# A change to a kernel

A Trainium2 kernel in raw Bass. Each change is traced through the code before it is run; then its result is given, and at the end why.

## The inputs

From the reference program:

~~~python
kernel_name = 'mk_hybrid_d1_jaxref_r4_18c4ee'
~~~

The reference program's inputs, by name, type and shape:

~~~text
L0_attn_a_x: float32 [16, 512, 256]
L0_attn_a_Wq: float32 [256, 256]
L0_attn_a_Wk: float32 [256, 256]
L0_attn_a_Wv: float32 [256, 256]
L0_attn_a_Wo: float32 [256, 256]
L0_attn_b_Wq: float32 [256, 256]
L0_attn_b_bq: float32 [256]
L0_attn_b_Wk: float32 [256, 256]
L0_attn_b_bk: float32 [256]
L0_attn_b_Wv: float32 [256, 256]
L0_attn_b_bv: float32 [256]
L0_attn_b_Wf: float32 [16, 256]
L0_attn_b_bf: float32 [16]
L0_attn_b_Wo: float32 [256, 256]
L0_attn_b_bo: float32 [256]
L0_ffn_router_w: float32 [64, 256]
L0_ffn_w_gate: float32 [64, 256, 192]
L0_ffn_w_up: float32 [64, 256, 192]
L0_ffn_w_down: float32 [64, 192, 256]
L0_ffn_ws_gate_up: float32 [256, 384]
L0_ffn_ws_down: float32 [192, 256]
~~~

## The kernel

This version passes the check below. Parts that the changes do not touch are left out, as marked.

~~~python
import numpy as np
def wait(eng, sem, value):
    if not isinstance(value, int) or value > 0:
        eng.wait_ge(sem, value)
def passed_by(eng, passed):
    eng.sem_inc(passed, 1)
def walk(eng, total, trip, look_back, stages):
    deepest = max(lag for lag, _ in stages)
    lead = trip * -(-(deepest + look_back) // trip)
    def step(s, k, peeled):
        for lag, stage in stages:
            if not peeled or 0 <= s - lag < total:
                stage(s - lag, (k - lag) % trip)
# ... lines 14 to 22 left out
def attention_project(nc, dram, x_in, wq, wk, wv, const, ahead):
# ... lines 24 to 28 left out
    P, D, H, DK = 128, 256, 16, 16
    TPB, TRIP = 4, 8
    S = TPB * P
    SEQS = 16
    TILES = SEQS * TPB
    HALF = DK // 2
    with ExitStack() as ctx:
        def sb(name, shape, dt=fp32):
            return ctx.enter_context(nc.sbuf_tensor("a1_" + name, shape, dt))
        def pb(name, shape, dt=fp32):
            return ctx.enter_context(nc.psum_tensor("a1_" + name, shape, dt))
        def sem(name):
            return nc.alloc_semaphore("a1_" + name)
# ... lines 42 to 44 left out
        ident = const["ident_sb"]
# ... lines 46 to 61 left out
        parts = sb("parts", [P, 2, 3, 4, S], bf16)
# ... lines 63 to 66 left out
        const_in, w_turned, w_copied, setup = sem("const_in"), sem("w_turned"), sem("w_copied"), sem("setup")
# ... lines 68 to 77 left out
        def _(sp):
# ... lines 79 to 87 left out
            def store_v(n, k):
                if k % TPB == TPB - 1:
                    sp.wait_ge(v_copied, n + 1)
                    first = (n - TPB + 1) * P
# ... lines 92 to 104 left out
        def _(pool):
# ... lines 106 to 114 left out
            def split(n, k):
                j, u = k % TPB, k % 2
                pool.wait_ge(mid_done, n + 1)
                nc.gpsimd.tensor_tensor(parts[:, k // TPB, 2, :, j * P:(j + 1) * P], rest[:, u, :].rearrange("p (g t) -> p g t", g=4), parts[:, k // TPB, 1, :, j * P:(j + 1) * P],
                                        ALU.subtract).then_inc(low_done, 1)
            def rotated(n, k):
# ... lines 121 to 123 left out
                nc.gpsimd.tensor_tensor(qk[:, u, :], rot_cos[:, u, :], rot_sin[:, u, :], ALU.add).then_inc(qk_done, 1)
            walk(pool, TILES, TRIP, TRIP, [(0, inverse_deviation), (4, rotated), (7, split)])
        @block.vector
        def _(dve):
            for i in range(6):
                dve.wait_ge(w_turned, i + 1)
                for c in range(2):
                    dst = w_qk[:, c, i * P:(i + 1) * P] if i < 4 else w_v[:, c, (i - 4) * P:(i - 3) * P]
                    last = nc.vector.tensor_copy(dst, ps_t[i % 2][:, c, :])
                last.then_inc(w_copied, 1)
# ... lines 134 to 141 left out
            def normalise(n, k):
# ... lines 143 to 145 left out
                nc.vector.tensor_scalar(xn[:, j, :], xt[:, k, :], mean_var[:, j, 0:1], rstd[:, j],
                                        ALU.subtract, ALU.mult).then_inc(xn_done, 1)
            def rotate(n, k):
# ... lines 149 to 153 left out
                heads = ps_qk[u][:].rearrange("p (h d) -> p h d", d=DK)
# ... lines 155 to 162 left out
            def remainder(n, k):
# ... lines 164 to 166 left out
                nc.vector.tensor_tensor(rest[:, u, :].rearrange("p (g t) -> p g t", g=4), ps_t[u][:], parts[:, k // TPB, 0, :, j * P:(j + 1) * P],
                                        ALU.subtract).then_inc(rest_done, 1)
            walk(dve, TILES, TRIP, TRIP, [(0, statistics), (4, rotate), (6, remainder), (1, normalise)])
        @block.scalar
        def _(act):
            for held, source in ahead:
                act.dma_start(held, source).then_inc(ahead_loaded, 16)
            def evacuate_x(n, k):
# ... lines 175 to 177 left out
                nc.scalar.activation(xnT[:, u], ps_x[:], ACT.Copy).then_inc(xnT_done, 1)
            def evacuate_v(n, k):
# ... lines 180 to 183 left out
                nc.scalar.activation(v[:, k // TPB, j, :], ps_v[u][:], ACT.Copy).then_inc(v_copied, 1)
            def high(n, k):
# ... lines 186 to 189 left out
                nc.scalar.activation(parts[:, k // TPB, 0, :, j * P:(j + 1) * P], ps_t[u][:], ACT.Copy).then_inc(high_done, 1)
            def middle(n, k):
                j, u = k % TPB, k % 2
                act.wait_ge(rest_done, n + 1)
                nc.scalar.activation(parts[:, k // TPB, 1, :, j * P:(j + 1) * P], rest[:, u, :].rearrange("p (g t) -> p g t", g=4), ACT.Copy).then_inc(mid_done, 1)
            walk(act, TILES, TRIP, TRIP, [(7, middle), (2, evacuate_x), (3, evacuate_v), (5, high)])
            act.wait_ge(ahead_loaded, 16 * len(ahead))
        @block.tensor
        def _(pe):
            pe.wait_ge(const_in, 16 * 6)
            for i in range(6):
                wait(pe, w_copied, i - 1)
                for c in range(2):
                    last = nc.tensor.transpose(ps_t[i % 2][:, c, :], w_rows[:, i, c * P:(c + 1) * P], ident[:])
                last.then_inc(w_turned, 1)
            pe.wait_ge(w_copied, 6)
            def turn_x(n, k):
# ... lines 207 to 209 left out
                for c in range(2):
                    last = nc.tensor.transpose(ps_x[:, c, :], xn[:, j, c * P:(c + 1) * P], ident[:])
                last.then_inc(x_turned, 1)
            def project(n, k):
# ... lines 214 to 218 left out
                last.then_inc(qk_projected, 1)
                wait(pe, v_copied, n - 1)
                for c in range(2):
                    last = nc.tensor.matmul(ps_v[u][:], xnT[:, u, c, :], w_v[:, c, :], start=c == 0, stop=c == 1)
                last.then_inc(v_projected, 1)
            def turn_qk(n, k):
                j, u = k % TPB, k % 2
                pe.wait_ge(qk_done, n + 1)
                wait(pe, rest_done, n - 1)
                for g in range(4):
                    last = nc.tensor.transpose(ps_t[u][:, g, :], qk[:, u, g * P:(g + 1) * P], ident[:])
                last.then_inc(qk_turned, 1)
            walk(pe, TILES, TRIP, TRIP, [(2, turn_x), (3, project), (5, turn_qk)])
def attention_mix(nc, dram, x_in, x_out, const):
    import concourse.bass as bass
    from concourse import mybir
    from contextlib import ExitStack
    fp32, bf16 = mybir.dt.float32, mybir.dt.bfloat16
# ... lines 237 to 252 stand in the diff
        def pb(name, shape, dt=fp32):
            return ctx.enter_context(nc.psum_tensor("a2_" + name, shape, dt))
        def sem(name):
            return nc.alloc_semaphore("a2_" + name)
        woT = sb("woT", [P, 2, D])
        ident, wo_rows = const["ident_sb"], const["wo_rows"]
        qs = [sb(f"qs{u}", [P, H, S], bf16) for u in range(2)]
        ks = [sb(f"ks{u}", [P, H, S], bf16) for u in range(2)]
# ... lines 261 to 383 stand in the diff
        def _(pe):
# ... lines 385 to 556 stand in the diff
    fp32, bf16 = mybir.dt.float32, mybir.dt.bfloat16
    ALU, ACT, AX = mybir.AluOpType, mybir.ActivationFunctionType, mybir.AxisListType
    P, D, T, E, SF, CAP = 128, 256, 8192, 64, 192, 128
    SR = SF - P
    TILES, TPR = T // P, 4
    ROUNDS, S = TILES // TPR, TPR * P
    XB, RB, HELD = 3, 4, 4
    XT = 10
    MARK = -1e30
    GROUP = 4
    GROUPS = E // GROUP
    slots, slots_f = const["slots"], const["slots_f"]
    L_NORM, L_LOGITS, L_GATE = 1, 2, 3
    EARLY = ROUNDS // 2
    COUNTED = ROUNDS + L_GATE
    ASSIGN = [COUNTED + k // 2 for k in range(GROUPS)]
    def shared_at(r):
        return 2 * r + 2 if r < EARLY else r + EARLY + 2
    STEPS = shared_at(ROUNDS - 1) + 3
    with ExitStack() as ctx:
        def sb(name, shape, dt=fp32):
            return ctx.enter_context(nc.sbuf_tensor(f"{tag}f_" + name, shape, dt))
        def pb(name, shape, dt=fp32):
            return ctx.enter_context(nc.psum_tensor(f"{tag}f_" + name, shape, dt))
        def sem(name):
            return nc.alloc_semaphore(f"{tag}f_" + name)
        w_gu, w_d = const["ws_gate_up_sb"], const["ws_down_sb"]
        ident, rw_rows, spare_row = const["ident_sb"], const["rw_rows"], const["spare_row_sb"]
# ... lines 585 to 598 left out
        row = sb("row", [P, RB, TPR, D + E])
        x_turned = sb("x_turned", [P, 2, XT * S])
# ... lines 601 to 605 left out
        total = sb("total", [P, 2, TPR, 1])
# ... lines 607 to 610 left out
        count = sb("count", [P, E])
        number = sb("number", [P, E])
        empty = sb("empty", [P, E])
        act_g = sb("act_g", [P, 2, 2, S])
        hT = sb("hT", [P, 2, 2, S])
        xr = sb("xr", [P, 2, TPR, D])
        xo = sb("xo", [P, 2, TPR, D])
        ps_x = pb("ps_x", [P, 2, 2 * P])
        ps_l = pb("ps_l", [P, TPR * P])
        ps_c = pb("ps_c", [P, TPR * P])
        ps_h = [pb(f"ps_h{i}", [P, S]) for i in range(3)]
        ps_d = [pb(f"ps_d{q}", [P, 2, D]) for q in range(2)]
        setup, w_turned, w_copied, pad_stored = (sem(n) for n in ("setup", "w_turned", "w_copied", "pad_stored"))
        x_loaded = [sem(f"x_loaded{k}") for k in range(XB)]
        xr_loaded = [sem(f"xr_loaded{k}") for k in range(2)]
        row_stored = [sem(f"row_stored{k}") for k in range(RB)]
        stored = [sem(f"stored{k}") for k in range(2)]
        (stats_done, mv_done, ve_done, rstd_done, xn_done, x_was_turned, x_kept, logits_ready, top8_done, logit_done, exp_done, chosen_done,
# ... lines 629 to 634 left out
        gated, silu_done, h_done, down_done, down_copied, added = (sem(n) for n in (
# ... lines 636 to 646 left out
        def _(sp):
# ... lines 648 to 650 left out
            def load_residual(r):
                wait(sp, stored[r % 2], 16 * (r // 2))
                sp.dma_start(xr[:, r % 2], rounds_of(x_in, r)).then_inc(xr_loaded[r % 2], 16)
            def store_rows(s):
                sp.wait_ge(gate_done, s + 1)
                sp.dma_start(rounds_of(dram["rows"], s), row[:, s % RB]).then_inc(row_stored[s % RB], 16)
            def store(r):
                sp.wait_ge(added, 2 * (r + 1))
                sp.dma_start(rounds_of(x_out, r), xo[:, r % 2]).then_inc(stored[r % 2], 16)
# ... lines 660 to 662 left out
            sp.dma_start(dram["rows"][T:T + P, :], zeros[:]).then_inc(pad_stored, 16)
# ... lines 664 to 676 left out
        def _(pool):
# ... lines 678 to 701 left out
            def add(r):
                pool.wait_ge(xr_loaded[r % 2], 16 * (r // 2 + 1))
                for q in range(2):
                    half = xo[:, r % 2, 2 * q:2 * q + 2, :]
# ... lines 706 to 709 left out
        def _(dve):
# ... lines 711 to 727 left out
            def normalise(s):
# ... lines 729 to 742 left out
            def shift(s):
# ... lines 744 to 764 left out
            def reach(k):
                dve.wait_ge(counted, 1)
                heads = slice(GROUP * k, GROUP * (k + 1))
# ... lines 768 to 792 left out
        def _(act):
            def keep(q):
                def stage(s):
                    act.wait_ge(x_was_turned, 2 * s + q + 1)
                    wait(act, gated, 3 * (s - XT + 1))
                    first = (TPR * (s % XT) + 2 * q) * P
                    nc.scalar.activation(x_turned[:, :, first:first + 2 * P], ps_x[:], ACT.Copy).then_inc(x_kept, 1)
# ... lines 800 to 830 left out
                def stage(s):
                    pe.wait_ge(xn_done, TPR * s + 2 * q + 2)
                    wait(pe, x_kept, 2 * s + q)
                    for t in range(2):
                        for c in range(2):
                            last = nc.tensor.transpose(ps_x[:, c, t * P:(t + 1) * P], row[:, s % RB, 2 * q + t, c * P:(c + 1) * P], ident[:])
                    last.then_inc(x_was_turned, 1)
# ... lines 838 to 914 left out
    P, D, T, E, F = 128, 256, 8192, 64, 192
    PAIRS, C = E // 2, 2
# ... lines 917 to 919 left out
    slots, slots_f = const["slots"], const["slots_f"]
    L_SAME, L_TURN, L_GU, L_TURN_H, L_DOWN, L_SCATTER = 2, 3, 4, 5, 6, 7
    with ExitStack() as ctx:
        def sb(name, shape, dt=fp32):
            return ctx.enter_context(nc.sbuf_tensor(f"{tag}e_" + name, shape, dt))
        def pb(name, shape, dt=fp32):
            return ctx.enter_context(nc.psum_tensor(f"{tag}e_" + name, shape, dt))
        def sem(name):
            return nc.alloc_semaphore(f"{tag}e_" + name)
        ident, spare_row = const["ident_sb"], const["spare_row_sb"]
# ... lines 930 to 1034 left out
                def stage(i):
                    act.wait_ge(h_ready, 2 * i + j + 1)
                    wait(act, h_done, 2 * (i - 2) + j + 1)
                    nc.scalar.activation(act_g[:, i % 2, j, :], ps_h[j][:, 0, :], ACT.Silu).then_inc(silu_done, 1)
# ... lines 1039 to 1064 left out
                def stage(i):
                    e = 2 * i + j
                    dve.wait_ge(silu_done, e + 1)
                    wait(dve, h_turned, i - 1)
                    nc.vector.scalar_tensor_tensor(h[:, i % 2, j, :], act_g[:, i % 2, j, :], xg[:, i % XB, j, D + e:D + e + 1], ps_h[j][:, 1, :],
                                                   ALU.mult, ALU.mult).then_inc(h_done, 1)
# ... lines 1071 to 1081 left out
    ALU, ACT, AX = mybir.AluOpType, mybir.ActivationFunctionType, mybir.AxisListType
    P, D, H, DK, B = 128, 256, 16, 16, 8
# ... lines 1084 to 1086 left out
    VW = 2 * DK
# ... lines 1088 to 1092 left out
    L_NORM, L_TURN, L_VF, L_LOGS, L_FEED, L_PHI, L_UPTO, L_EXPAND, L_S, L_PV, L_OUT, L_ADD = 1, 2, 3, 4, 6, 7, 8, 10, 11, 12, 13, 14
# ... lines 1094 to 1096 left out
        def sb(name, shape, dt=fp32):
            return ctx.enter_context(nc.sbuf_tensor("b_" + name, shape, dt))
        def pb(name, shape, dt=fp32):
            return ctx.enter_context(nc.psum_tensor("b_" + name, shape, dt))
        def sem(name):
            return nc.alloc_semaphore("b_" + name)
# ... lines 1103 to 1107 left out
        ident = const["ident_sb"]
# ... lines 1109 to 1144 left out
        spread = sb("spread", [P, 2, H, STEPS, COLS])
        weight = sb("weight", [P, 2, H, P])
        o_sb = sb("o_sb", [P, 2, 4 * P])
        den = sb("den", [P, 2, H])
        att = sb("att", [P, 2, D])
        attT = sb("attT", [P, 2, 2, P])
        xo = sb("xo", [P, B, D])
        ps_p = pb("ps_p", [P, SG * P])
        ps_a = pb("ps_a", [P, SG * P])
        ps_s = [pb(f"ps_s{u}", [P, HALVES, PAIR * P]) for u in range(ROWS)]
        ps_o = pb("ps_o", [P, 4, P])
        ps_w = pb("ps_w", [P, 4, P])
        setup, masks_done, w_turned, w_copied = (sem(n) for n in ("setup", "masks_done", "w_turned", "w_copied"))
        x_loaded = [sem(f"x_loaded{k}") for k in range(HOLD)]
        stored = [sem(f"stored{k}") for k in range(B)]
# ... lines 1160 to 1179 left out
            def store(n):
                sp.wait_ge(added, n + 1)
                sp.dma_start(group_rows(x_out, n), xo[:, n % B, :]).then_inc(stored[n % B], 16)
# ... lines 1183 to 1353 left out
            def copy_output(n):
                act.wait_ge(o_ready, n + 1)
                wait(act, o_turned, n - 1)
                nc.scalar.activation(o_sb[:, n % 2, :], ps_o[:].rearrange("p i a -> p (i a)"), ACT.Identity, bias=den_eps[:]).then_inc(o_copied, 1)
            def copy_att(n):
                act.wait_ge(att_turned, n + 1)
                wait(act, out_ready, n - 1)
                nc.scalar.activation(attT[:, n % 2], ps_w[:, 0:2, :], ACT.Copy).then_inc(attT_done, 1)
# ... lines 1362 to 1416 left out
            def mix_values(n):
                pe.wait_ge(weight_done, ROWS * (n + 1))
                wait(pe, o_copied, n)
                for i in range(4):
                    for j in range(4):
                        h = 4 * i + j
                        last = nc.tensor.matmul(ps_o[VW * j:VW * (j + 1), i, :], v_aug[:, n % VB, h, :], weight[:, n % 2, place(h), :], start=True, stop=True)
                last.then_inc(o_ready, 1)
# ... lines 1425 to 1430 left out
            def turn_att(n):
                pe.wait_ge(att_done, n + 1)
                for c in range(2):
                    last = nc.tensor.transpose(ps_w[:, c, :], att[:, n % 2, c * P:(c + 1) * P], ident[:])
                last.then_inc(att_turned, 1)
# ... lines 1436 to 1447 left out
    P, D, E, SF, STEPS = 128, 256, 64, 192, 16
    held, ahead = {}, []
# ... lines 1450 to 1474 left out
    for name, parts in (("b_vf", "vf"), ("b_o", "o")):
        tile, at = hold(name, [P, sum(a["L0_attn_b_b" + m].shape[0] for m in parts)]), 0
# ... lines 1477 to 1488 left out
    P, D, T, E, SEQS, S = 128, 256, 8192, 64, 16, 512
# ... lines 1490 to 1492 left out
    split = {"parts": scratch("parts", (SEQS, 12, P, S), bf16), "v": scratch("v", (T, D))}
# ... lines 1494 to 1506 left out
        held, ahead = held_constants(nc, ctx, a)
# ... lines 1508 to 1519 left out
    P, S, DK, T = 128, 512, 16, 8192
# ... lines 1521 to 1525 left out
    step, col = p // 8, p % 8
# ... lines 1527 to 1555 left out
~~~

## The check

Each version is built for the chip and then run in the instruction-level simulator with its race detector on. The run must end, and the outputs must be finite and agree with the reference within bounds. A version can fail by a data race, a semaphore race, a deadlock, NaN or inf, wrong values, a read of memory that it has not written, or a refusal by the build. The simulator fills memory that was never written with NaN and refuses most reads of bytes that still belong to an earlier tile.

## Change 1, to the kernel above

~~~diff
--- before.py
+++ after.py
@@ -237,16 +237,33 @@
     ALU, ACT, AX = mybir.AluOpType, mybir.ActivationFunctionType, mybir.AxisListType
     P, D, H, DK, S = 128, 256, 16, 16, 512
     SEQS, QT = 16, S // P
-    PERIOD = 2 * H
+    PAIRS = H // 2
+    PERIOD = 2 * PAIRS
+    TOTAL = SEQS * PAIRS
+    HALF = H // 2
+    VW = 2 * DK
     Q_PARTS = (0, 0, 1, 1, 0, 2)
     K_PARTS = (0, 1, 0, 1, 2, 0)
-    SLOTS = len(Q_PARTS)
-    K_MAX = SLOTS * DK
-    K_ALL = K_MAX + 2
-    HALF = H // 2
-    VW = 2 * DK
-    L_TURN, L_MSPLIT, L_S, L_PV, L_OCOPY, L_OTURN, L_ONORM = 1, 2, 12, 17, 18, 19, 20
-    L_ATT = L_ONORM + 1
+    MAX_SLOTS = 3
+    ROW = ((0, 16, 32, 48, 64, 80), (64, 80, 96, 0, 16, 32))
+    SHIFT_ROW = (96, 48)
+    K_ALL = (98, 112)
+    L_TURN, L_S, L_MIX, L_OCOPY, L_OTURN = 1, 6, 8, 9, 10
+    L_ATT, L_OUT, L_STORE = (10, 12), (11, 13), 14
+    def turns_in_order(order, total):
+        at, n = {}, 0
+        for s in range(total):
+            for name, lag, every, phase in order:
+                if 0 <= s - lag < TOTAL and (s - lag) % every == phase:
+                    at[name, s] = n
+                    n += 1
+        return at
+    M_RING, S_RING = 2, 3
+    M_ORDER = [("max0", 0, 1, 0), ("max1", 0, 1, 0), ("shift", L_TURN, 4, 3), ("output", L_OTURN, 2, 1), ("max2", 0, 1, 0), ("max3", 0, 1, 0),
+               ("out0", L_OUT[0], PAIRS, PAIRS - 1), ("out1", L_OUT[1], PAIRS, PAIRS - 1)]
+    S_ORDER = [(f"score{i}", L_S, 1, 0) for i in range(8)] + [(f"att{q}", L_ATT[q], PAIRS, PAIRS - 1) for q in range(2)]
+    M_AT, S_AT = turns_in_order(M_ORDER, TOTAL + 16), turns_in_order(S_ORDER, TOTAL + 16)
+    M_PERIOD, S_PERIOD = 2 * (4 * PAIRS + 2 + PAIRS // 2 + 2), 2 * (8 * PAIRS + 2)
     with ExitStack() as ctx:
         def sb(name, shape, dt=fp32):
             return ctx.enter_context(nc.sbuf_tensor("a2_" + name, shape, dt))
@@ -261,123 +278,168 @@
         vs = sb("vs", [P, QT, D])
         va = [sb(f"va{u}", [P, QT, H * VW]) for u in range(2)]
         xr = [sb(f"xr{u}", [P, QT, D]) for u in range(2)]
-        row_max = sb("row_max", [P, 2, QT, H])
-        m_parts = sb("m_parts", [HALF, 2, 2, S], bf16)
+        row_max = sb("row_max", [P, 2, QT, 2, 4])
+        high = sb("high", [P, QT, 2, 4], bf16)
+        high_low = sb("high_low", [P, QT, 2, 2, 4])
+        m_parts = sb("m_parts", [2 * HALF, 2, S], bf16)
         probs = sb("probs", [P, 2, 4, QT, S])
         o_sb = sb("o_sb", [P, 2, S])
         rden = sb("rden", [P, 2, QT, 4])
         att = sb("att", [P, 2, QT, D])
         attT = sb("attT", [P, 2, 4, P])
         xo = sb("xo", [P, 2, 2, D])
-        ps_m = [pb(f"ps_m{u}", [P, S]) for u in range(2)]
-        ps_s = [pb(f"ps_s{u}", [P, 2, S]) for u in range(2)]
+        ps_m = [pb(f"ps_m{u}", [P, 2, S]) for u in range(M_RING)]
+        ps_s = [pb(f"ps_s{u}", [P, S]) for u in range(S_RING)]
         ps_o = pb("ps_o", [P, S])
-        ps_w = pb("ps_w", [P, 4, P])
-        w_turned, w_copied, ones_set = sem("w_turned"), sem("w_copied"), sem("ones_set")
+        w_turned, w_copied = sem("w_turned"), sem("w_copied")
+        rows_set = [sem(f"rows_set{u}") for u in range(2)]
         va_zeroed, va_ones = sem("va_zeroed"), sem("va_ones")
-        qk_loaded = [[sem(f"qk_loaded{u}{f}") for f in range(2)] for u in range(2)]
+        first_loaded = [[sem(f"first_loaded{u}{f}") for f in range(2)] for u in range(2)]
+        rest_loaded = [[sem(f"rest_loaded{u}{f}") for f in range(2)] for u in range(2)]
         v_loaded, va_done, pool_passed = sem("v_loaded"), sem("va_done"), sem("pool_passed")
         xr_loaded = [sem(f"xr_loaded{u}") for u in range(2)]
         m_loaded = [sem(f"m_loaded{f}") for f in range(2)]
-        max_ready, max_done, m_turned, m_high, m_low = (sem(n) for n in ("max_ready", "max_done", "m_turned", "m_high", "m_low"))
-        s_ready, exp_done, pv_done, o_copied, o_turned, rden_done, o_normed = (sem(n) for n in (
-            "s_ready", "exp_done", "pv_done", "o_copied", "o_turned", "rden_done", "o_normed"))
-        att_turned, attT_done, projected, added = (sem(n) for n in ("att_turned", "attT_done", "projected", "added"))
+        m_filled, m_drained, s_filled, s_drained = sem("m_filled"), sem("m_drained"), sem("s_filled"), sem("s_drained")
+        high_set, high_wide, low_set = sem("high_set"), sem("high_wide"), sem("low_set")
+        pv_done, o_copied, rden_done = sem("pv_done"), sem("o_copied"), sem("rden_done")
         stored = [sem(f"stored{q}") for q in range(2)]
         block = ctx.enter_context(nc.Block())
-        class Head:
+        class Pair:
             def __init__(self, base, k):
                 self.base, self.k = base, k
-                self.h, self.u = k % H, k // H % 2
-            def count(self, per_period, extra):
-                return self.base * per_period + extra
-        def uses(step, first, period=PERIOD):
-            n = -((first - step.k) // period)
-            n = step.base * (PERIOD // period) + n
-            return min(max(0, n), SEQS * H // period) if isinstance(n, int) else n
-        def walk_heads(eng, stages):
+                self.p, self.u = k % PAIRS, k // PAIRS % 2
+            def count(self, per_pair, extra):
+                return self.base * PERIOD * per_pair + self.k * per_pair + extra
+            def ahead(self, pairs):
+                return Pair(self.base, self.k + pairs)
+        def turn_of(table, per_period, name, step):
+            if isinstance(step.base, int):
+                return table.get((name, PERIOD * step.base + step.k), -1)
+            first = table[name, PERIOD + step.k]
+            assert table[name, TOTAL - 2 * PERIOD + step.k] - first == (TOTAL // PERIOD - 3) * per_period
+            return step.base * per_period + (first - per_period)
+        def m_turn(name, step):
+            return turn_of(M_AT, M_PERIOD, name, step)
+        def s_turn(name, step):
+            return turn_of(S_AT, S_PERIOD, name, step)
+        def m_bank(name, step):
+            s = step.k if not isinstance(step.base, int) else PERIOD * step.base + step.k
+            return ps_m[M_AT[name, s if isinstance(step.base, int) else PERIOD + s] % M_RING]
+        def s_bank(name, step):
+            s = step.k if not isinstance(step.base, int) else PERIOD * step.base + step.k
+            return ps_s[S_AT[name, s if isinstance(step.base, int) else PERIOD + s] % S_RING]
+        def walk_pairs(eng, stages):
             deepest = max(lag for lag, _ in stages)
-            total = SEQS * H
             def step(base, k, peeled):
                 for lag, stage in stages:
-                    if peeled and not 0 <= PERIOD * base + k - lag < total:
+                    if peeled and not 0 <= PERIOD * base + k - lag < TOTAL:
                         continue
-                    stage(Head(base, k - lag), Head(base, k))
+                    stage(Pair(base, k - lag), Pair(base, k))
             for k in range(PERIOD):
                 step(0, k, True)
-            with eng.Fori(1, SEQS // 2) as base:
+            with eng.Fori(1, TOTAL // PERIOD) as base:
                 for k in range(PERIOD):
                     step(base, k, False)
             for k in range(deepest):
-                step(SEQS // 2, k, True)
-        A_TURN = (H - 1 + L_ATT, H - 1 + L_ATT + 8)
-        A_PROJ = (H - 1 + L_ATT + 1, H - 1 + L_ATT + 9)
-        def ps_w_free(pe, step):
-            wait(pe, m_low, uses(step, HALF - 1 + L_TURN, HALF))
-            wait(pe, o_normed, uses(step, 3 + L_OTURN, 4))
-            wait(pe, attT_done, uses(step, A_TURN[0], H) + uses(step, A_TURN[1], H))
-            wait(pe, added, uses(step, A_PROJ[0], H) + uses(step, A_PROJ[1], H))
+                step(TOTAL // PERIOD, k, True)
         @block.sync
         def _(sp):
-            def load_qk(b, u, f):
-                wait(sp, s_ready, 2 * (H * (b - 2) + HALF * (f + 1)))
-                heads = slice(f * HALF, (f + 1) * HALF)
+            def load_qk(b, u, f, slots, loaded):
                 for tiles, parts_of, half in ((qs, Q_PARTS, 0), (ks, K_PARTS, 2)):
-                    for slot, part in enumerate(parts_of):
-                        src = dram["parts"][b, 4 * part + half + f].rearrange("(h d) t -> d h t", d=DK)
-                        sp.dma_start(tiles[u][slot * DK:(slot + 1) * DK, heads, :], src).then_inc(qk_loaded[u][f], 16)
-            def load_m(b, u, f):
-                wait(sp, m_low, 2 * b + f + 1)
-                wait(sp, m_high, 2 * b + f + 1)
-                heads = slice(f * HALF, (f + 1) * HALF)
-                for part in range(2):
-                    sp.dma_start(qs[u][K_MAX + part:K_MAX + part + 1, heads, :], m_parts[:, f, part, :]).then_inc(m_loaded[f], 16)
-            def sequence(b, u, last):
-                load_m(b, u, 0)
+                    for slot in slots:
+                        src = dram["parts"][b, 4 * parts_of[slot] + half + f].rearrange("(g e d) t -> e d g t", e=2, d=DK)
+                        for e in range(2):
+                            row = ROW[e][slot]
+                            sp.dma_start(tiles[u][row:row + DK, f * HALF + e:(f + 1) * HALF:2, :], src[e]).then_inc(loaded[u][f], 16)
+            def scores_read(seq, f):
+                wait(sp, s_filled, s_turn("score7", seq.ahead(4 * f + 3 + L_S)) + 1)
+            def load_m(seq, u, f):
+                wait(sp, m_drained, m_turn("shift", seq.ahead(4 * f + 3 + L_TURN)) + 1)
+                for e in range(2):
+                    for r in range(2):
+                        row, at = SHIFT_ROW[e] + r, e * HALF + r * 4
+                        sp.dma_start(qs[u][row:row + 1, f * HALF + e:(f + 1) * HALF:2, :], m_parts[at:at + 4, f, :]).then_inc(m_loaded[f], 16)
+            def sequence(seq, b, u, last):
+                before = seq.ahead(-PAIRS)
+                if not last:
+                    scores_read(before, 0)
+                    load_qk(b + 1, 1 - u, 0, range(MAX_SLOTS), first_loaded)
+                    if isinstance(b, int) and b == 0:
+                        sp.wait_ge(rows_set[1], 3)
+                    load_qk(b + 1, 1 - u, 0, range(MAX_SLOTS, len(Q_PARTS)), rest_loaded)
+                load_m(seq, u, 0)
                 wait(sp, va_done, b)
                 sp.dma_start(vs[:], x_rows(dram["v"], b)).then_inc(v_loaded, 16)
                 if not last:
-                    for f in range(2):
-                        load_qk(b + 1, 1 - u, f)
-                load_m(b, u, 1)
-                wait(sp, added, 2 * (b - 1))
+                    scores_read(before, 1)
+                    load_qk(b + 1, 1 - u, 1, range(MAX_SLOTS), first_loaded)
+                    load_qk(b + 1, 1 - u, 1, range(MAX_SLOTS, len(Q_PARTS)), rest_loaded)
+                load_m(seq, u, 1)
+                wait(sp, m_drained, m_turn("out1", before.ahead(-1 + L_OUT[1])) + 1)
                 sp.dma_start(xr[u][:], x_rows(x_in, b)).then_inc(xr_loaded[u], 16)
             def x_rows(t, b):
                 return t[bass.ds(b * S, S), :].rearrange("(t p) d -> p t d", p=P)
             for f in range(2):
-                load_qk(0, 0, f)
-            sequence(0, 0, False)
-            sequence(1, 1, False)
-            with sp.Fori(1, SEQS // 2 - 1) as i:
+                load_qk(0, 0, f, range(MAX_SLOTS), first_loaded)
+            sp.wait_ge(rows_set[0], 3)
+            for f in range(2):
+                load_qk(0, 0, f, range(MAX_SLOTS, len(Q_PARTS)), rest_loaded)
+            for b in range(4):
+                sequence(Pair(b // 2, b % 2 * PAIRS), b, b % 2, False)
+            with sp.Fori(2, SEQS // 2 - 1) as i:
                 for u in range(2):
-                    sequence(2 * i + u, u, False)
-            sequence(SEQS - 2, 0, False)
-            sequence(SEQS - 1, 1, True)
+                    sequence(Pair(i, u * PAIRS), 2 * i + u, u, False)
+            for b in (SEQS - 2, SEQS - 1):
+                sequence(Pair(b // 2, b % 2 * PAIRS), b, b % 2, b == SEQS - 1)
         @block.gpsimd
         def _(pool):
             def heads_of(u):
                 return va[u][:].rearrange("p t (h w) -> p t h w", w=VW)
             for u in range(2):
-                nc.gpsimd.memset(ks[u][K_MAX:K_ALL, :, :], 1.0).then_inc(ones_set, 1)
-            pool.wait_ge(ones_set, 2)
+                nc.gpsimd.memset(ks[u][32:64, 1::2, :], -1.0).then_inc(rows_set[u], 1)
+                nc.gpsimd.memset(qs[u][32:64, 1::2, :], 0.0).then_inc(rows_set[u], 1)
+                nc.gpsimd.memset(ks[u][96:98, 0::2, :], -1.0).then_inc(rows_set[u], 1)
+                pool.wait_ge(rows_set[u], 3)
             for u in range(2):
                 nc.gpsimd.memset(va[u][:], 0.0).then_inc(va_zeroed, 1)
             pool.wait_ge(va_zeroed, 2)
             for u in range(2):
                 nc.gpsimd.memset(heads_of(u)[:, :, :, DK:DK + 1], 1.0).then_inc(va_ones, 1)
             pool.wait_ge(va_ones, 2)
-            def spread(b, u):
-                pool.wait_ge(v_loaded, 16 * (b + 1))
-                wait(pool, pv_done, H * (b - 1))
+            def split(n, step):
+                if n.k % 4 != 3:
+                    return
+                group = n.k // 4
+                pool.wait_ge(m_drained, m_turn("max3", n) + 1)
+                passed_by(pool, pool_passed)
+                nc.gpsimd.tensor_copy(high[:], row_max[:, group % 2]).then_inc(high_set, 1)
+                pool.wait_ge(high_set, quarter(n))
+                passed_by(pool, pool_passed)
+                nc.gpsimd.tensor_copy(high_low[:, :, :, 0, :], high[:]).then_inc(high_wide, 1)
+                pool.wait_ge(high_wide, quarter(n))
+                nc.gpsimd.tensor_tensor(high_low[:, :, :, 1, :], row_max[:, group % 2], high_low[:, :, :, 0, :], ALU.subtract).then_inc(low_set, 1)
+            def spread(n, step):
+                if n.p != 0:
+                    return
+                pool.wait_ge(v_loaded, eighth(n, 16))
+                wait(pool, pv_done, n.count(2, -2 * PAIRS))
                 passed_by(pool, pool_passed)
                 for t in range(QT):
-                    last = nc.gpsimd.tensor_copy(heads_of(u)[:, t, :, 0:DK], vs[:, t, :].rearrange("p (h d) -> p h d", d=DK))
+                    last = nc.gpsimd.tensor_copy(heads_of(n.u)[:, t, :, 0:DK], vs[:, t, :].rearrange("p (h d) -> p h d", d=DK))
                 last.then_inc(va_done, 1)
-            def store(b, u):
-                for q in range(2):
-                    pool.wait_ge(added, 2 * b + q + 1)
-                    pool.dma_start(x_out[bass.ds(b * S + q * 2 * P, 2 * P), :].rearrange("(t p) d -> p t d", p=P), xo[:, q]).then_inc(stored[q], 16)
-            walk(pool, SEQS, 2, 2, [(0, spread), (2, store)])
+            def quarter(n):
+                return n.base * (PERIOD // 4) + n.k // 4 + 1
+            def eighth(n, per):
+                return n.base * (PERIOD // PAIRS * per) + (n.k // PAIRS + 1) * per
+            def store(q):
+                def stage(n, step):
+                    if n.p != PAIRS - 1:
+                        return
+                    pool.wait_ge(m_drained, m_turn(f"out{q}", n.ahead(L_OUT[q])) + 1)
+                    row = n.base * (2 * S) + (n.k // PAIRS) * S + q * 2 * P
+                    pool.dma_start(x_out[bass.ds(row, 2 * P), :].rearrange("(t p) d -> p t d", p=P), xo[:, q]).then_inc(stored[q], 16)
+                return stage
+            walk_pairs(pool, [(L_TURN, split), (L_S, spread), (L_OUT[0] + 1, store(0)), (L_OUT[1] + 1, store(1))])
             for q in range(2):
                 pool.wait_ge(stored[q], 16 * SEQS)
         @block.tensor
@@ -385,172 +447,172 @@
             for i in range(2):
                 wait(pe, w_copied, i)
                 for c in range(2):
-                    last = nc.tensor.transpose(ps_w[:, c, :], wo_rows[:, i, c * P:(c + 1) * P], ident[:])
+                    last = nc.tensor.transpose(ps_m[0][:, 0, c * P:(c + 1) * P], wo_rows[:, i, c * P:(c + 1) * P], ident[:])
                 last.then_inc(w_turned, 1)
             pe.wait_ge(w_copied, 2)
             def max_products(t):
                 def stage(n, step):
-                    u, h = n.u, n.h
-                    if h % HALF == 0 and t == 0:
-                        pe.wait_ge(qk_loaded[u][h // HALF], 16 * 2 * SLOTS * (n.base + 1))
-                    wait(pe, max_done, n.count(QT * PERIOD, QT * n.k + t - 1))
-                    nc.tensor.matmul(ps_m[t % 2][:], qs[u][0:K_MAX, h, t * P:(t + 1) * P], ks[u][0:K_MAX, h, :],
-                                     start=True, stop=True).then_inc(max_ready, 1)
-                return stage
-            def turn_max(n, step):
-                if n.h % HALF != HALF - 1:
+                    u = n.u
+                    if n.p % 4 == 0 and t == 0:
+                        pe.wait_ge(first_loaded[u][n.p // 4], 16 * 4 * MAX_SLOTS * (n.base + 1))
+                    name = f"max{t}"
+                    wait(pe, m_drained, m_turn(name, step) + 1 - M_RING)
+                    for e in range(2):
+                        rows = slice(ROW[e][0], ROW[e][0] + MAX_SLOTS * DK)
+                        last = nc.tensor.matmul(m_bank(name, step)[:, e, :], qs[u][rows, 2 * n.p + e, t * P:(t + 1) * P], ks[u][rows, 2 * n.p + e, :],
+                                                start=True, stop=True)
+                    last.then_inc(m_filled, 1)
+                return stage
+            def turn_shift(n, step):
+                if n.p % 4 != 3:
                     return
-                pe.wait_ge(max_done, n.count(QT * PERIOD, QT * (n.k + 1)))
-                ps_w_free(pe, step)
-                h0 = n.h - HALF + 1
+                pe.wait_ge(low_set, n.base * (PERIOD // 4) + n.k // 4 + 1)
+                wait(pe, m_drained, m_turn("shift", step) + 1 - M_RING)
+                bank = m_bank("shift", step)
                 for t in range(QT):
-                    last = nc.tensor.transpose(ps_w[0:HALF, t, :], row_max[:, n.u, t, h0:h0 + HALF], ident[:])
-                last.then_inc(m_turned, 1)
-            def scores(half):
+                    last = nc.tensor.transpose(bank[0:2 * HALF, 0, t * P:(t + 1) * P], high_low[:, t].rearrange("p e r g -> p (e r g)"), ident[:])
+                last.then_inc(m_filled, 1)
+            def scores(i):
                 def stage(n, step):
-                    u, h = n.u, n.h
-                    if isinstance(n.base, int) and n.base == 0 and n.k == 0:
-                        pe.wait_ge(ones_set, 2)
-                    if h % HALF == 0 and half == 0:
-                        pe.wait_ge(m_loaded[h // HALF], n.count(64, 32 * (n.k // H + 1)))
-                    wait(pe, exp_done, n.count(2 * PERIOD, 2 * n.k + half - 1))
-                    for i in range(2):
-                        t = 2 * half + i
-                        last = nc.tensor.matmul(ps_s[half][:, i, :], ks[u][0:K_ALL, h, t * P:(t + 1) * P], qs[u][0:K_ALL, h, :],
-                                                start=True, stop=True)
-                    last.then_inc(s_ready, 1)
-                return stage
-            def mix_values(first):
+                    u, e, t = n.u, i // QT, i % QT
+                    if n.p % 4 == 0 and i == 0:
+                        f = n.p // 4
+                        pe.wait_ge(rest_loaded[u][f], 16 * 4 * (len(Q_PARTS) - MAX_SLOTS) * (n.base + n.k // PERIOD + 1))
+                        pe.wait_ge(rows_set[u], 3)
+                        pe.wait_ge(m_loaded[f], n.base * 128 + n.k // PAIRS * 64 + 64)
+                    name = f"score{i}"
+                    wait(pe, s_drained, s_turn(name, step) + 1 - S_RING)
+                    h = 2 * n.p + e
+                    nc.tensor.matmul(s_bank(name, step)[:], ks[u][0:K_ALL[e], h, t * P:(t + 1) * P], qs[u][0:K_ALL[e], h, :],
+                                     start=True, stop=True).then_inc(s_filled, 1)
+                return stage
+            def mix_values(second):
                 def stage(n, step):
-                    if (n.h % 4 == 0) != first:
-                        return
-                    t = n.h % 4
-                    group = n.k // 4
+                    t = 2 * (n.k % 2) + second
+                    group = n.k // 2
                     if t == 0:
-                        pe.wait_ge(exp_done, n.count(2 * PERIOD, 2 * n.k + 8))
-                        wait(pe, o_copied, n.count(PERIOD // 4, group))
-                        if n.h == 0:
-                            pe.wait_ge(va_done, n.count(2, n.k // H + 1))
+                        pe.wait_ge(s_drained, s_turn("score7", n.ahead(1 + L_S)) + 1)
+                        wait(pe, o_copied, n.base * (PERIOD // 2) + group)
+                        if n.p == 0:
+                            pe.wait_ge(va_done, n.base * 2 + n.k // PAIRS + 1)
+                    h0 = 4 * (n.p // 2)
                     for j in range(4):
-                        h = n.h - t + j
-                        last = nc.tensor.matmul(ps_o[VW * j:VW * (j + 1), :], va[n.u][:, t, h * VW:(h + 1) * VW],
+                        last = nc.tensor.matmul(ps_o[VW * j:VW * (j + 1), :], va[n.u][:, t, (h0 + j) * VW:(h0 + j + 1) * VW],
                                                 probs[:, group % 2, j, t, :], start=t == 0, stop=t == QT - 1)
                     last.then_inc(pv_done, 1)
                 return stage
             def turn_output(n, step):
-                if n.h % 4 != 3:
+                if n.p % 2 != 1:
                     return
-                group = n.k // 4
-                pe.wait_ge(o_copied, n.count(PERIOD // 4, group + 1))
-                ps_w_free(pe, step)
+                group = n.k // 2
+                pe.wait_ge(o_copied, n.base * (PERIOD // 2) + group + 1)
+                wait(pe, m_drained, m_turn("output", step) + 1 - M_RING)
+                bank = m_bank("output", step)
                 for t in range(QT):
-                    last = nc.tensor.transpose(ps_w[:, t, :], o_sb[:, group % 2, t * P:(t + 1) * P], ident[:])
-                last.then_inc(o_turned, 1)
+                    last = nc.tensor.transpose(bank[:, 0, t * P:(t + 1) * P], o_sb[:, group % 2, t * P:(t + 1) * P], ident[:])
+                last.then_inc(m_filled, 1)
             def turn_att(q):
                 def stage(n, step):
-                    if n.h != H - 1:
+                    if n.p != PAIRS - 1:
                         return
-                    pe.wait_ge(o_normed, n.count(PERIOD // 4, n.k // 4 + 1))
-                    ps_w_free(pe, step)
+                    pe.wait_ge(m_drained, m_turn("output", n.ahead(L_OTURN)) + 1)
+                    wait(pe, s_drained, s_turn(f"att{q}", step) + 1 - S_RING)
+                    bank = s_bank(f"att{q}", step)
                     for t in range(2):
                         for c in range(2):
-                            last = nc.tensor.transpose(ps_w[:, 2 * t + c, :], att[:, n.u, 2 * q + t, c * P:(c + 1) * P], ident[:])
-                    last.then_inc(att_turned, 1)
+                            at = (2 * t + c) * P
+                            last = nc.tensor.transpose(bank[:, at:at + P], att[:, n.u, 2 * q + t, c * P:(c + 1) * P], ident[:])
+                    last.then_inc(s_filled, 1)
                 return stage
             def project(q):
                 def stage(n, step):
-                    if n.h != H - 1:
+                    if n.p != PAIRS - 1:
                         return
-                    pe.wait_ge(attT_done, n.count(4, 2 * (n.k // H) + q + 1))
-                    ps_w_free(pe, step)
-                    out = ps_w[:].rearrange("p a b -> p (a b)")
+                    pe.wait_ge(s_drained, s_turn(f"att{q}", n.ahead(L_ATT[q])) + 1)
+                    wait(pe, m_drained, m_turn(f"out{q}", step) + 1 - M_RING)
+                    bank = m_bank(f"out{q}", step)
                     for t in range(2):
                         for c in range(2):
-                            last = nc.tensor.matmul(out[:, t * D:(t + 1) * D], attT[:, q, 2 * t + c, :], woT[:, c, :], start=c == 0, stop=c == 1)
-                    last.then_inc(projected, 1)
-                return stage
-            walk_heads(pe, [(0, max_products(0)), (L_S, scores(0)), (0, max_products(1)), (L_PV, mix_values(False)), (0, max_products(2)),
-                      (L_S, scores(1)), (0, max_products(3)), (L_PV, mix_values(True)), (L_TURN, turn_max), (L_OTURN, turn_output),
-                      (A_TURN[0] - H + 1, turn_att(0)), (A_PROJ[0] - H + 1, project(0)),
-                      (A_TURN[1] - H + 1, turn_att(1)), (A_PROJ[1] - H + 1, project(1))])
+                            last = nc.tensor.matmul(bank[:, 0, t * D:(t + 1) * D], attT[:, q, 2 * t + c, :], woT[:, c, :], start=c == 0, stop=c == 1)
+                    last.then_inc(m_filled, 1)
+                return stage
+            walk_pairs(pe, [(0, max_products(0)), (L_S, scores(0)), (L_S, scores(1)), (L_MIX + 1, mix_values(1)),
+                            (0, max_products(1)), (L_S, scores(2)), (L_S, scores(3)), (L_TURN, turn_shift), (L_OTURN, turn_output),
+                            (0, max_products(2)), (L_S, scores(4)), (L_S, scores(5)), (L_MIX, mix_values(0)),
+                            (0, max_products(3)), (L_S, scores(6)), (L_S, scores(7)),
+                            (L_ATT[0], turn_att(0)), (L_ATT[1], turn_att(1)), (L_OUT[0], project(0)), (L_OUT[1], project(1))])
         @block.vector
         def _(dve):
             for i in range(2):
                 dve.wait_ge(w_turned, i + 1)
                 for c in range(2):
-                    last = nc.vector.tensor_copy(woT[:, c, i * P:(i + 1) * P], ps_w[:, c, :])
+                    last = nc.vector.tensor_copy(woT[:, c, i * P:(i + 1) * P], ps_m[0][:, 0, c * P:(c + 1) * P])
                 last.then_inc(w_copied, 1)
-            def maxima(half):
+            def maxima(t):
                 def stage(n, step):
-                    for t in (2 * half, 2 * half + 1):
-                        dve.wait_ge(max_ready, n.count(QT * PERIOD, QT * n.k + t + 1))
-                        nc.vector.tensor_reduce(row_max[:, n.u, t, n.h:n.h + 1], ps_m[t % 2][:], AX.X, ALU.max).then_inc(max_done, 1)
-                return stage
-            def low_max(n, step):
-                if n.h % HALF != HALF - 1:
+                    name = f"max{t}"
+                    dve.wait_ge(m_filled, m_turn(name, step) + 1)
+                    nc.vector.tensor_reduce(row_max[:, n.k // 4 % 2, t, :, n.p % 4], m_bank(name, step)[:], AX.X, ALU.max).then_inc(m_drained, 1)
+                return stage
+            def copy_shift(n, step):
+                if n.p % 4 != 3:
                     return
-                f = n.h // HALF
-                dve.wait_ge(m_high, n.count(4, n.k // HALF + 1))
-                nc.vector.scalar_tensor_tensor(m_parts[:, f, 1, :], ps_w[0:HALF].rearrange("p a b -> p (a b)"), -1.0, m_parts[:, f, 0, :],
-                                               ALU.mult, ALU.subtract).then_inc(m_low, 1)
+                f = n.p // 4
+                dve.wait_ge(m_filled, m_turn("shift", step) + 1)
+                wait(dve, m_loaded[f], n.base * 128 + n.k // PAIRS * 64)
+                nc.vector.tensor_copy(m_parts[:, f, :], m_bank("shift", step)[0:2 * HALF, 0, :]).then_inc(m_drained, 1)
             def normalise(n, step):
-                if n.h % 4 != 3:
+                if n.p % 2 != 1:
                     return
-                group = n.k // 4
-                dve.wait_ge(o_turned, n.count(PERIOD // 4, group + 1))
-                heads = ps_w[:].rearrange("p t (j w) -> p t j w", w=VW)
+                group = n.k // 2
+                dve.wait_ge(m_filled, m_turn("output", step) + 1)
+                heads = m_bank("output", step)[:, 0, :].rearrange("p (t j w) -> p t j w", t=QT, w=VW)
                 nc.vector.reciprocal(rden[:, group % 2], heads[:, :, :, DK]).then_inc(rden_done, 1)
-                dve.wait_ge(rden_done, n.count(PERIOD // 4, group + 1))
-                h0 = n.h - 3
+                dve.wait_ge(rden_done, n.base * (PERIOD // 2) + group + 1)
+                h0 = 4 * (n.p // 2)
                 dst = att[:, n.u, :, h0 * DK:(h0 + 4) * DK].rearrange("p t (j d) -> p t j d", d=DK)
                 over = rden[:, group % 2].rearrange("p t (j o) -> p t j o", o=1).to_broadcast([P, QT, 4, DK])
-                nc.vector.tensor_tensor(dst, heads[:, :, :, 0:DK], over, ALU.mult).then_inc(o_normed, 1)
+                nc.vector.tensor_tensor(dst, heads[:, :, :, 0:DK], over, ALU.mult).then_inc(m_drained, 1)
             def residual(q):
                 def stage(n, step):
-                    if n.h != H - 1:
+                    if n.p != PAIRS - 1:
                         return
-                    dve.wait_ge(projected, n.count(4, 2 * (n.k // H) + q + 1))
+                    dve.wait_ge(m_filled, m_turn(f"out{q}", step) + 1)
                     if q == 0:
-                        dve.wait_ge(xr_loaded[n.u], n.count(16, 16 * (n.k // PERIOD + 1)))
-                    wait(dve, stored[q], n.count(32, 16 * (n.k // H)))
-                    out = ps_w[:].rearrange("p a b -> p (a b)").rearrange("p (t d) -> p t d", d=D)
-                    nc.vector.tensor_tensor(xo[:, q], out, xr[n.u][:, 2 * q:2 * q + 2, :], ALU.add).then_inc(added, 1)
-                return stage
-            walk_heads(dve, [(0, maxima(0)), (L_MSPLIT, low_max), (A_PROJ[0] - H + 2, residual(0)), (A_PROJ[1] - H + 2, residual(1)),
-                       (L_ONORM, normalise), (0, maxima(1))])
+                        dve.wait_ge(xr_loaded[n.u], n.base * 16 + n.k // PERIOD * 16 + 16)
+                    wait(dve, stored[q], n.base * 32 + n.k // PAIRS * 16)
+                    out = m_bank(f"out{q}", step)[:, 0, :].rearrange("p (t d) -> p t d", d=D)
+                    nc.vector.tensor_tensor(xo[:, q], out, xr[n.u][:, 2 * q:2 * q + 2, :], ALU.add).then_inc(m_drained, 1)
+                return stage
+            walk_pairs(dve, [(0, maxima(0)), (0, maxima(1)), (L_TURN, copy_shift), (L_OTURN, normalise), (0, maxima(2)), (0, maxima(3)),
+                             (L_OUT[0], residual(0)), (L_OUT[1], residual(1))])
         @block.scalar
         def _(act):
-            def high_max(n, step):
-                if n.h % HALF != HALF - 1:
+            def exponentials(i):
+                def stage(n, step):
+                    group, j, t = n.k // 2, 2 * (n.k % 2) + i // QT, i % QT
+                    if j == 0:
+                        wait(act, pv_done, n.count(2, t + 1 - 2 * QT))
+                    name = f"score{i}"
+                    act.wait_ge(s_filled, s_turn(name, step) + 1)
+                    nc.scalar.activation(probs[:, group % 2, j, t, :], s_bank(name, step)[:], ACT.Exp, scale=DK ** -0.5).then_inc(s_drained, 1)
+                return stage
+            def copy_output(n, step):
+                if n.p % 2 != 1:
                     return
-                f = n.h // HALF
-                act.wait_ge(m_turned, n.count(4, n.k // HALF + 1))
-                wait(act, m_loaded[f], n.count(64, 32 * (n.k // H)))
-                nc.scalar.activation(m_parts[:, f, 0, :], ps_w[0:HALF].rearrange("p a b -> p (a b)"), ACT.Copy, scale=-1.0).then_inc(m_high, 1)
-            def exponentials(n, step):
-                group = n.k // 4
-                if n.h % 4 == 0:
-                    wait(act, pv_done, n.count(PERIOD, n.k - 4))
-                for half in range(2):
-                    act.wait_ge(s_ready, n.count(2 * PERIOD, 2 * n.k + half + 1))
-                    nc.scalar.activation(probs[:, group % 2, n.h % 4, 2 * half:2 * half + 2, :], ps_s[half][:], ACT.Exp,
-                                         scale=DK ** -0.5).then_inc(exp_done, 1)
-            def copy_output(n, step):
-                if n.h % 4 != 3:
-                    return
-                group = n.k // 4
-                act.wait_ge(pv_done, n.count(PERIOD, n.k + 1))
-                wait(act, o_turned, n.count(PERIOD // 4, group - 1))
+                group = n.k // 2
+                act.wait_ge(pv_done, n.count(2, 2))
+                wait(act, m_filled, m_turn("output", n.ahead(L_OTURN - 4)) + 1)
                 nc.scalar.activation(o_sb[:, group % 2, :], ps_o[:], ACT.Copy).then_inc(o_copied, 1)
             def copy_att(q):
                 def stage(n, step):
-                    if n.h != H - 1:
+                    if n.p != PAIRS - 1:
                         return
-                    act.wait_ge(att_turned, n.count(4, 2 * (n.k // H) + q + 1))
-                    nc.scalar.activation(attT[:, q], ps_w[:], ACT.Copy).then_inc(attT_done, 1)
-                return stage
-            walk_heads(act, [(L_MSPLIT, high_max), (A_TURN[0] - H + 2, copy_att(0)), (A_TURN[1] - H + 2, copy_att(1)), (L_OCOPY, copy_output),
-                       (L_S, exponentials)])
+                    act.wait_ge(s_filled, s_turn(f"att{q}", step) + 1)
+                    nc.scalar.activation(attT[:, q], s_bank(f"att{q}", step)[:].rearrange("p (a b) -> p a b", b=P), ACT.Copy).then_inc(s_drained, 1)
+                return stage
+            walk_pairs(act, [(L_S, exponentials(0)), (L_S, exponentials(1)), (L_OCOPY, copy_output)]
+                       + [(L_S, exponentials(i)) for i in range(2, 8)] + [(L_ATT[0], copy_att(0)), (L_ATT[1], copy_att(1))])
 def moe_front(nc, tag, dram, x_in, x_out, const):
     from concourse import mybir
     from contextlib import ExitStack
~~~

### Trace

1. Hunks in order.
- Constants: the head walk becomes a pair walk, with PERIOD 16, TOTAL 128, VW 32, a row layout, and turn tables M_AT and S_AT.
- Buffers: `row_max`, `high`, `high_low` and `m_parts` are reshaped; `ps_m` is 2 x [P,2,S], `ps_s` 3 x [P,S]; `ps_w` is gone.
- Semaphores: `m_filled/m_drained` and `s_filled/s_drained` replace the per-kind counters; `rows_set`, `first_loaded` and `rest_loaded` are new.
- Sync: split q/k loads, `load_m` and gated sequences.
- Pool: memsets, `split`, `spread` and stores by pair.
- PE, DVE and ACT: all stages are rewritten on the turn tables.

2. Space. `ps_m` takes 2 x 4 KiB = 4 banks, `ps_s` 3, `ps_o` 1: eight. SBUF: `m_parts` falls from 4 KiB to 2 KiB, `row_max` from 512 to 256 bytes, and `high_low` plus `high` add 320 bytes. The sum shrinks.

3. Row coverage. Even heads: slots at rows 0 to 95, shift at 96 and 97, K=98. Odd heads: slots 3-5 at 0 to 47, shift at 48 and 49, slots 0-2 at 64 to 111, K=112. Are rows 50 to 63 unwritten? `qs[u][32:64, 1::2]` is set to 0.0 and the same rows of `ks` to -1.0, so they contribute 0. Shift rows of `ks` are -1 in both layouts, and `qs` receives +high and +low, so the score is reduced by the maximum. Every contracted row is written.

4. Can the memset destroy slot 5 of odd heads at rows 32-47? Those belong to `rest_loaded`. Sync has `sp.wait_ge(rows_set[0], 3)` before the rest of u=0, and for u=1 `sp.wait_ge(rows_set[1], 3)` at b=0. First loads touch rows 0-47 of even and 64-111 of odd heads; the memsets touch 32-63 of odd and 96-97 of even. The bytes are disjoint because the head differs. Order holds where bytes overlap.

5. DMA shapes. `(g e d) t -> e d g t` gives [16,4,512] per e; the target `f*8+e : (f+1)*8 : 2` has 4 heads, head 8f+2g+e. `m_parts[at:at+4, f, :]` with at = 8e+4r matches `(e r g)` of the transpose; its 2048 elements meet [1,4,512]. The operand form is [n,S] to [1,n,S], now with a head stride. Counts per load: 2 tiles x 3 slots x 2 = 12 DMAs, 192, equal to `16 * 4 * MAX_SLOTS`. `m_loaded` rises 64 per sequence, and PE awaits base*128 + k//8*64 + 64.

6. Does the shared order agree across engines? M_ORDER is max0, max1, shift, output, max2, max3, out0, out1. PE's filling stages appear in that order, and DVE's list is the same. S_ORDER is score0-7, att0, att1; PE and ACT keep it. Per period M: 64+4+8+2+2 = 80; S: 128+4 = 132. 80%2 = 0 and 132%3 = 0, so bank choice is static inside the loop.

7. Dynamic turns use step 16+k. Negative k occurs: mix at step.k=0 asks `score7` at key 15; from 15 to 95 come 640 scores and 20 atts, 660 = 5*132, so the assertion holds. `copy_output` at step.k=0 asks `output` at 13; 13-10 = 3 is odd, so the key exists, and 13 to 93 holds 320+20+40+10+10 = 400. `split` at step.k=0 asks `max3` at 15, valid. Sync's keys 17, 20, 21, 24, 25, 28, 29 and 32 fit their phases. The last peeled base 8 reaches step 141, below 144.

8. Ring reuse. A fill of turn n waits m_drained >= n-1, so turn n-2 is drained; s waits n-2, so turn n-3 is drained. Early `get` misses return -1 and skip. Max e=0 uses rows 0-47 and e=1 rows 64-111, different row tiles; the Trainium skill's PSUM page forbids two row tiles in one bank at once, but `[:, e, :]` are separate 2 KiB banks. Setup use of `ps_m[0]` closes at `pe.wait_ge(w_copied, 2)`.

9. Shift chain. Group g: `split` at step 4g+4 waits max3 of pair 4g+3, writes `high`, waits `high_set`, then `high_wide`, then low. Could group g+1 overwrite `high_low` while PE reads it? Its first write waits max3 of pair 4g+7, whose PE fill follows turn_shift g at step 4g+4; the tensor-engine page states that matmuls complete in order. `row_max` half g%2 is rewritten at step 4g+8, after PE passed `low_set`. `m_parts` waits `m_loaded[f]` of the previous sequence.

10. Loads. `scores_read(before, f)` waits score7 of pairs 3 or 7 of b-1 before buffer 1-u is filled; maxima of b-1 are earlier still. Shift rows of b in buffer u follow the reads of b-2, awaited in the sequence for b-1. For b=15 the sequence 14 did this for 13. xr[u] waits out1 of b-2: for b=2, key 20, pair 7.

11. Probabilities. For j=0, `n.count(2, t+1-8)` is 4(g-2)+t+1 at pair 2g: mix t of group g-2. The t=3 mix runs at PE step 2g+6, before score2; exp3 is in the same step, so no cycle. j>0 follows on the same ACT queue. Mix t=0 waits score7 of pair n+1 at step n+7, one earlier.

12. `ps_o`: mix0 of group g+1 at step 2g+10 waits `o_copied`; ACT's copy waits pv_done 4g+4, given by mix1 earlier in that PE step. ACT first runs exp0 and exp1, whose scores precede mix1. `o_sb` waits output of pair n-4. Each j has its own quadrant, so `start` flags do not cross.

13. Tail. att0 waits the same step's normalise, placed ahead in both lists. project0 is one step later. xo waits stored 16*b. Middle example base=3, step.k=2: out0 has n.k=-9, sequence 4, u=0, xr count 48-16+16 = 48 = three loads. Spread waits 2*idx-16, all mixes of b-2. Sync order by step is 8b+1, 8b+4, 8b+5, 8b+8, 8b+4, each before its consumers, and it waits on nothing later than they need.

14. Numbers. The maximum uses three of six products, which shifts it only slightly and cancels in the normalisation.

15. Forecast: no fault was found. The riskiest new access is the odd-head slot 5 load over memset rows 32-47, closed by the `rows_set` waits. What remains is how exactly interleaved even and odd head bytes are told apart, and the strided shift DMA. A pass is expected.

Verdict before the run: it passes the check (chance of passing: 80 in 100).

### Result

The version passed the check.

## Why change 1 passed

A near version deadlocked:

~~~text
DeadlockException: Deadlock detected!
simulate(): machine quiescent with 7 timeline(s) still parked — deadlock:
  Core 0: SP waits for DVE, DVE waits for PE, PE waits for SP.
  The program has branches, so an instruction said to be still to come may never run.
  Core 0: SP is stuck at I-1977 (DMACopy, kernel.py:361): a2_m_drained (Sem122) is 81 and must be >= 93. DVE I-4817 (TensorReduce, kernel.py:555) adds 1 on each pass of its loop, and DVE is stuck in that loop at I-4870; 89 more instructions would add to it.
[cut]
~~~

From that version to this one:

~~~diff
--- before.py
+++ after.py
@@ -478,5 +478,5 @@
                     if n.p % 4 == 0 and i == 0:
                         f = n.p // 4
-                        pe.wait_ge(rest_loaded[u][f], 16 * 4 * (len(Q_PARTS) - MAX_SLOTS) * (n.base + 1))
+                        pe.wait_ge(rest_loaded[u][f], 16 * 4 * (len(Q_PARTS) - MAX_SLOTS) * (n.base + n.k // PERIOD + 1))
                         pe.wait_ge(rows_set[u], 3)
                         pe.wait_ge(m_loaded[f], n.base * 128 + n.k // PAIRS * 64 + 64)
~~~

The easiest break is the wait that holds PE's scores for their q/k rows. Scores run `L_S` = 6 steps late, so in the loop `n.k` goes negative. At base 1, step k=2, `n.k` is -4: `u` = 1, `n.p` = 4, which is sequence 1, f=1. Buffer 1 has then been loaded once, 12 DMAs or 192. The passing line computes `n.base + n.k // PERIOD + 1` = 1-1+1 = 1, hence 192. The near version used `n.base + 1` = 2, hence 384, which includes sequence 3's load.

The message fits. The first period makes 70 M turns, step 16 five and step 17 five, and `max0` of step 18 brings `a2_m_drained` to 81. PE then stops at `scores(0)` and DVE waits for the next fill. SP needs 93: `shift` of step 20 is turn 92, the `load_m` of sequence 2, f=0. SP issues sequence 3's f=1 load only after that, so the cycle closes. The message names the engines and counter; PE's exact wait is derived from the code.

The rule comes from the code: a count must cover the load this use needs and none whose issue depends on later work. `first_loaded` keeps `n.base + 1` safely because `max_products` has lag 0, so `n.k` stays 0 to 15.

The trace in hindsight. The forecast was right. One description in step 1 is wrong: `high` and `high_low` are new buffers, not reshaped ones; nothing in the verdict rests on it. Steps 6, 7, 10 and 13 carry the verdict, with the turn counts, the negative keys and SP's order 8b+1, 8b+4, 8b+5, 8b+8, 8b+4.

The decisive check is missing. Step 5 counts `first_loaded` and `m_loaded` but never evaluates the `rest_loaded` count at negative `n.k`. Step 13's "it waits on nothing later than they need" speaks for SP; nobody tested PE's demand on `rest_loaded`. Step 13 did floor a negative index correctly, but for `xr_loaded`.

Step 15's doubts rested on a guess about the checker. The pass settles that the simulator accepts the interleaved head bytes and the strided shift DMA; it settles nothing about the chip.

To carry over. When a lagged stage in a software-pipelined loop waits on a per-buffer load count, evaluate that count at the loop's negative local indices: a missing floor term can demand a load that is issued only after the waiting engine moves on.
